# A change to a kernel

A Trainium2 kernel in Tile for eight cores. Each change is traced through the code before it is run; then its result is given, and at the end why.

## The inputs

From the reference program:

~~~python
kernel_name = 'mk_flamingo_gated_d1_seqx_r2_3cc987'
~~~

The reference program's inputs, by name, type and shape, before any split over the cores:

~~~text
x: bfloat16 [8, 512, 1024]
ctx_2048: bfloat16 [8, 512, 1024]
g_xattn: bfloat16 [1]
g_ffn: bfloat16 [1]
L0_xattn_time_decay: bfloat16 [1024]
L0_xattn_time_first: bfloat16 [1024]
L0_ffn_w1: bfloat16 [4096, 1024]
L0_ffn_b1: bfloat16 [4096]
L0_ffn_w2: bfloat16 [1024, 4096]
L0_ffn_b2: bfloat16 [1024]
~~~

## The kernel

This version passes the check below.

~~~python
import math
from contextlib import ExitStack
from concourse import bass, mybir
from concourse.libnrt import PhysicalAddress, get_dma_mask_from_physical, logical_to_physical_core_id
from concourse.masks import make_identity
F = mybir.dt.float32
FR = mybir.dt.float32r
B = mybir.dt.bfloat16
H = mybir.dt.float16
ACT = mybir.ActivationFunctionType
OP = mybir.AluOpType
AX = mybir.AxisListType.X
ENG = mybir.EngineType
EIGHT = ("core_a", "core_b", "hbm")
GROUPS = [list(range(8))]
MAGIC = 1536.0
QMAX = 127.0
C28 = 28.0 * math.log(2.0)
NEG = -1.0e30
def input_shard_spec():
    return {
        "x": (EIGHT, None, None),
        "ctx_2048": (EIGHT, None, None),
        "L0_ffn_w1": (EIGHT, None),
        "L0_ffn_w2": (EIGHT, None),
    }
def kernel(tc, ins, outs):
    nc = tc.nc
    with nc.allow_low_precision(reason="float32r, fp16 and bf16 intermediates"):
        with tc.manual_schedule(engines={ENG.PE, ENG.DVE, ENG.Activation}):
            _body(tc, nc, ins, outs[0])
def _body(tc, nc, ins, out):
    v, s, g, pe, sy = nc.vector, nc.scalar, nc.gpsimd, nc.tensor, nc.sync
    x_in, c_in = ins["x"][0], ins["ctx_2048"][0]
    w1_in, w2_in = ins["L0_ffn_w1"], ins["L0_ffn_w2"]
    with ExitStack() as st:
        P = st.enter_context(tc.sbuf_pool(name="persist", bufs=1))
        PB = st.enter_context(tc.sbuf_pool(name="pb", bufs=2))
        PS = st.enter_context(tc.psum_pool(name="ps", bufs=2))
        def bank(shape, dt, name, tag):
            return PS.tile(shape, dt, name=name, tag=tag)
        st1 = ExitStack()
        S1 = st1.enter_context(tc.sbuf_pool(name="s1", bufs=1, side="right"))
        R1 = st1.enter_context(tc.sbuf_pool(name="r1", bufs=2, side="right"))
        x = S1.tile([128, 4, 1024], B, name="x")
        ctx = S1.tile([128, 4, 1024], B, name="ctx")
        w1x = P.tile([128, 6, 1024], B, name="w1", tag="W1_3")
        w1 = w1x[:, 0:4]
        nD = w1x[:, 4:6].rearrange("p a (b f) -> p (a b) f", f=512)
        w2 = P.tile([128, 4096], B, name="w2")
        pack = P.tile([48, 128], B, name="pack")
        gb = P.tile([128, 2], B, name="gb")
        b2b = P.tile([128, 1024], B, name="b2b")
        for a in (0, 2, 1, 3):
            sy.dma_start(out=x[:, a, :], in_=x_in[a * 128 : (a + 1) * 128, :])
        sy.dma_start(out=gb[:, 0:1], in_=ins["g_xattn"][:].partition_broadcast(128))
        sy.dma_start(out=gb[:, 1:2], in_=ins["g_ffn"][:].partition_broadcast(128))
        sy.dma_start(out=pack[0:32, :], in_=ins["L0_ffn_b1"].rearrange("(a p) -> a p", p=128))
        sy.dma_start(out=pack[32:40, :], in_=ins["L0_xattn_time_decay"].rearrange("(a p) -> a p", p=128))
        sy.dma_start(out=pack[40:48, :], in_=ins["L0_xattn_time_first"].rearrange("(a p) -> a p", p=128))
        sy.dma_start(out=w1[:, 0, :], in_=w1_in[0:128, :])
        sy.dma_start(out=ctx[:], in_=c_in.rearrange("(a p) c -> p a c", p=128))
        sy.dma_start(out=w1[:, 1:4, :], in_=w1_in[128:512, :].rearrange("(a p) c -> p a c", p=128))
        own = (sy.partition_id() // 4) * 2048
        sy.dma_start(out=w2[:, 0:2048], in_=w2_in[:, bass.ds(own, 2048)])
        sy.dma_start(out=w2[:, 2048:4096], in_=w2_in[:, bass.ds(2048 - own, 2048)])
        sy.dma_start(out=b2b[:], in_=ins["L0_ffn_b2"][:].partition_broadcast(128))
        idf = P.tile([128, 128], F, name="idf")
        make_identity(nc, idf[:])
        onf = P.tile([128, 128], F, name="onf")
        g.memset(onf[:], 1.0)
        cst = P.tile([128, 4], F, name="cst")
        g.memset(cst[:, 0:1], MAGIC)
        g.memset(cst[:, 1:2], -0.5)
        g.memset(cst[:, 2:3], -MAGIC)
        g.memset(cst[:, 3:4], 2 * MAGIC)
        idb = P.tile([128, 128], B, name="idb")
        idh = P.tile([128, 128], H, name="idh")
        idn = P.tile([128, 128], H, name="idn")
        idr = P.tile([128, 128], FR, name="idr")
        onr = S1.tile([128, 128], FR, name="onr")
        mnr = S1.tile([128, 128], FR, name="mnr")
        mnb = S1.tile([128, 128], B, name="mnb")
        wrm = S1.tile([128, 512], B, name="wrm")
        v.tensor_copy(idb[:], idf[:])
        v.tensor_copy(idr[:], idf[:])
        v.tensor_copy(idh[:], idf[:])
        v.tensor_scalar(idn[:], idf[:], -1.0, None, OP.mult)
        v.tensor_copy(onr[:], onf[:])
        v.tensor_scalar(mnr[:], onf[:], 1.0 / 1024, None, OP.mult)
        v.tensor_scalar(mnb[:], onf[:], 1.0 / 1024, None, OP.mult)
        v.memset(wrm[:], 0.0)
        dif = S1.tile([128, 129], B, name="dif")
        g.memset(dif[:], 0.0)
        g.affine_select(out=dif[:], in_=dif[:], compare_op=OP.not_equal, fill=1.0, base=0,
                        pattern=[[-1, 129]], channel_multiplier=1)
        g.affine_select(out=dif[:], in_=dif[:], compare_op=OP.not_equal, fill=-1.0, base=1,
                        pattern=[[-1, 129]], channel_multiplier=1)
        S = S1.tile([128, 8, 513], F, name="S")
        g.memset(S[:, :, 0:1], NEG)
        gg = S1.tile([128, 4, 513], F, name="gg")
        g.memset(gg[:, :, 0:1], 0.0)
        def warm(n, tag, after=False, src=wrm):
            if after:
                v.memset(wrm[:, 0:2], 0.0)
            wp = bank([128, 512], F, "wp", tag)
            for i in range(n):
                pe.matmul(wp[:], idb[:], src[:, 0:512], start=True, stop=True, skip_group_check=True)
        th = P.tile([128, 2], F, name="th")
        ngr = S1.tile([128, 128], FR, name="ngr")
        gih = S1.tile([128, 128], H, name="gih")
        s.preload_act_table_set("sigmoid_and_others")
        prm = P.tile([128, 48], F, name="prm")
        b1c, uc = prm[:, 0:32], prm[:, 40:48]
        wc = P.tile([128, 8], F, name="wc")
        ew = P.tile([128, 8], F, name="ew")
        stats = S1.tile([128, 4, 2, 6], F, name="stats")
        mv = S1.tile([128, 4, 2], F, name="mv")
        rs = S1.tile([128, 4], F, name="rs")
        nm = S1.tile([128, 4], F, name="nm")
        xn = S1.tile([128, 4, 1024], FR, name="xn")
        ve = S1.tile([128, 4], F, name="ve")
        def bn(a):
            for j in range(2):
                v.bn_stats(stats[:, a, j, :], x[:, a, j * 512 : (j + 1) * 512])
            v.bn_aggr(mv[:, a, :], stats[:, a].rearrange("p j c -> p (j c)"))
            v.tensor_scalar(ve[:, a : a + 1], mv[:, a, 1:2], 0.0, 1e-5, OP.max, OP.add)
        def rstd(a, n):
            s.activation(rs[:, a : a + n], ve[:, a : a + n], ACT.Ln)
            s.activation(rs[:, a : a + n], rs[:, a : a + n], ACT.Exp, scale=-0.5)
        def nmean(eng, a, n=1):
            eng.scalar_tensor_tensor(nm[:, a : a + n], mv[:, a : a + n, 0], -1.0, rs[:, a : a + n], OP.mult, OP.mult)
        s.activation(xn[:, 2], x[:, 2], ACT.Identity, accum_out=stats[:, 2, 0, 0:1])
        s.activation(xn[:, 2], x[:, 2], ACT.Square, accum_out=stats[:, 2, 0, 1:2])
        bn(0)
        g.tensor_tensor(rs[:, 0:1], ve[:, 0:1], cst[:, 1:2], OP.pow)
        g.tensor_scalar(nm[:, 0:1], mv[:, 0, 0:1], rs[:, 0:1], -1.0, OP.mult, OP.mult)
        g.tensor_scalar(xn[:, 0], x[:, 0], rs[:, 0:1], nm[:, 0:1], OP.mult, OP.add)
        s.activation(th[:], gb[:], ACT.Tanh)
        s.preload_act_table_set("natural_log_exp_and_others")
        bn(1)
        rstd(1, 1)
        v.tensor_scalar(mv[:, 2, 0:1], stats[:, 2, 0, 0:1], 1.0 / 1024, None, OP.mult)
        v.bn_stats(stats[:, 3, 0, :], x[:, 3, 0:512])
        v.tensor_tensor(stats[:, 2, 0, 2:3], mv[:, 2, 0:1], mv[:, 2, 0:1], OP.mult)
        v.bn_stats(stats[:, 3, 1, :], x[:, 3, 512:1024])
        v.scalar_tensor_tensor(mv[:, 2, 1:2], stats[:, 2, 0, 1:2], 1.0 / 1024, stats[:, 2, 0, 2:3], OP.mult, OP.subtract)
        v.bn_aggr(mv[:, 3, :], stats[:, 3].rearrange("p j c -> p (j c)"))
        g.tensor_scalar(nm[:, 1:2], mv[:, 1, 0:1], rs[:, 1:2], -1.0, OP.mult, OP.mult)
        g.tensor_scalar(xn[:, 1], x[:, 1], rs[:, 1:2], nm[:, 1:2], OP.mult, OP.add)
        v.tensor_scalar(ve[:, 2:4], mv[:, 2:4, 1], 0.0, 1e-5, OP.max, OP.add)
        rstd(2, 2)
        pk = bank([128, 48], B, "pk", "st")
        pe.transpose(pk[:], pack[:], idb[0:48, 0:48])
        v.tensor_copy(prm[:], pk[:])
        nmean(v, 2)
        s.activation(xn[:, 2, 0:640], x[:, 2, 0:640], ACT.Identity, bias=nm[:, 2:3], scale=rs[:, 2:3])
        v.tensor_scalar(xn[:, 3], x[:, 3], mv[:, 3, 0:1], rs[:, 3:4], OP.subtract, OP.mult)
        v.tensor_scalar(xn[:, 2, 640:1024], x[:, 2, 640:1024], mv[:, 2, 0:1], rs[:, 2:3], OP.subtract, OP.mult)
        s.activation(wc[:], prm[:, 32:40], ACT.Exp)
        s.activation(ew[:], wc[:], ACT.Exp, scale=-1.0)
        sw = P.tile([128, 4, 2], F, name="sw")
        W1 = [P.tile([128, 8, 8, 128], B, name=f"W1_{a}") for a in range(2)]
        W1 += [P.tile([128, 8, 8, 128], B, name="W1_2"), None]
        sw1a = P.tile([128, 4, 8, 1], F, name="sw1a")
        wq = {}
        def w1_scale(a):
            v.tensor_reduce(sw[:, a, 0:1], w1[:, a, :], AX, OP.max, apply_absolute_value=True)
            v.tensor_scalar(sw[:, a, 0:1], sw[:, a, 0:1], 1.0 / QMAX, 1e-8, OP.mult, OP.max)
            v.reciprocal(sw[:, a, 1:2], sw[:, a, 0:1])
            if a < 2:
                w1_q(a, g)
        def w1_q(a, eng):
            wq[a] = q = PB.tile([128, 1024], H, name="q")
            eng.tensor_scalar(q[:], w1[:, a], sw[:, a, 1:2], MAGIC, OP.mult, OP.add)
        def q_clamp(a):
            v.tensor_scalar(wq[a][:], wq[a][:], MAGIC - QMAX, MAGIC + QMAX, OP.max, OP.min)
        def w1_tr(a, tags):
            q = wq[a]
            ps = [bank([128, 4, 128], F, "tp", tag) for tag in tags]
            for h in range(2):
                single = h == a % 2
                for k in range(4):
                    halves = (h,) if single else (0, 1)
                    for x in halves:
                        pe.matmul(ps[h][:, k], q[:, x * 512 + k * 128 : x * 512 + k * 128 + 128],
                                  idh[:] if single and h == 0 else idn[:],
                                  start=(k == 0 and x == halves[0]), stop=(k == 3 and x == halves[-1]),
                                  skip_group_check=True)
            wq[a] = ps
        def w1_evac(a, act, wt, h):
            cols, offs = ((2, 3), (-MAGIC, 2 * MAGIC)) if a % 2 == 0 else ((3, 0), (2 * MAGIC, MAGIC))
            dst, src = wt[:, 4 * h : 4 * h + 4], wq[a][h][:]
            if act:
                s.activation(dst, src, ACT.Identity, bias=cst[:, cols[h] : cols[h] + 1])
            else:
                v.tensor_scalar(dst, src, offs[h], None, OP.add)
        def q_tr(a, tag):
            tp = bank([128, 8, 128], H, "tp", tag)
            for k in range(8):
                pe.transpose(tp[:, k], wq[a][:, k * 128 : (k + 1) * 128], idh[:])
            wq[a] = tp
        def gather(*parts):
            outs = [dst for dst, src in parts]
            with tc.collective(replica_groups=GROUPS, shared_outs=outs, sems=1) as cc:
                i = 0
                for dst, src in parts:
                    i += cc.remote_dma_broadcast_einops(dst, src, remote_sem=cc.sems[0], repeat="R p f -> S p R f")
                cc.wait_inc(cc.sems[0], i, acquire=outs)
        class Gather:
            def __init__(self, *outs):
                self.outs, self.inc = list(outs), 0
                self.block = tc.collective(replica_groups=GROUPS, shared_outs=self.outs, sems=1)
                self.cc = self.block.__enter__()
            def send(self, dst, src):
                self.inc += self.cc.remote_dma_broadcast_einops(dst, src, remote_sem=self.cc.sems[0],
                                                                repeat="R p f -> S p R f")
            def done(self):
                self.cc.wait_inc(self.cc.sems[0], self.inc, acquire=self.outs)
                self.block.__exit__(None, None, None)
        def q_evac(a, act=False):
            wt = PB.tile([128, 8, 128], B, name="wt")
            if act:
                s.activation(wt[:], wq.pop(a)[:], ACT.Identity, bias=cst[:, 2:3])
            else:
                v.tensor_scalar(wt[:], wq.pop(a)[:], MAGIC, None, OP.subtract)
            return wt
        def W1flat(a):
            return W1[a][:].rearrange("p r k f -> p r (k f)")
        def w1_parts(a, wt):
            return (sw1a[:, a], sw[:, a, 0:1]), (W1flat(a), wt[:].rearrange("p k f -> p (k f)"))
        def emit_k(ps, c, more):
            for a in range(4):
                pe.matmul(ps[:, a * 128 : (a + 1) * 128], xn[:, a, c * 128 : (c + 1) * 128], idr[:],
                          start=(a == 0), stop=(a == 3 and not more), skip_group_check=True)
        nkm = S1.tile([128, 8], F, name="nkm")
        nbs = S1.tile([128, 8], F, name="nbs")
        bg = S1.tile([128, 8], F, name="bg")
        eks, kps = {}, {}
        def kmat(c):
            kps[c] = kp = bank([128, 512], F, "kp", ("k", "k", "st")[c % 3])
            emit_k(kp, c, False)
        def kview(c):
            return xn[:, :, c * 128 : (c + 1) * 128]
        def km(c):
            kp = kps.pop(c)
            v.tensor_reduce(nkm[:, c : c + 1], kp[:], AX, OP.max, negate=True)
            ek = R1.tile([128, 512], F, name="ek", bufs=4)
            s.activation(ek[:], kp[:], ACT.Exp, bias=nkm[:, c : c + 1])
            s.copy(kview(c).bitcast(F), kp[:].rearrange("p (a f) -> p a f", a=4))
            eks[c] = ek
        def sscan(c):
            v.tensor_tensor_scan(S[:, c, 1:513], ew[:, c : c + 1].to_broadcast([128, 512]), eks.pop(c)[:], 0.0,
                                 OP.mult, OP.add)
        def ln(c):
            s.activation(S[:, c, 1:513], S[:, c, 1:513], ACT.Ln, scale=float(2.0**28))
        sss, dvs, xps, dps, pps, sqs, stat, es = {}, {}, {}, {}, {}, {}, {}, {}
        x1 = P.tile([128, 8, 512], FR, name="x1")
        def dpm(c):
            g.tensor_tensor(kview(c).bitcast(F), kview(c).bitcast(F),
                            S[:, c, 0:512].rearrange("p (a f) -> p a f", a=4), OP.subtract)
        def gates(c):
            dp = kview(c).bitcast(F)
            gc = gg[:, c % 4, 1:513].rearrange("p (a f) -> p a f", a=4)
            s.activation(gc, dp, ACT.Sigmoid, bias=bg[:, c : c + 1], scale=-1.0)
            sss[c] = R1.tile([128, 512], F, name="ss", bufs=4)
            s.activation(sss[c][:].rearrange("p (a f) -> p a f", a=4), dp, ACT.Sigmoid, bias=nbs[:, c : c + 1], scale=-1.0)
        def dvm(c):
            dvs[c] = dv = bank([128, 512], F, "dv", "dv")
            for a in range(4):
                n = 129 if a < 3 else 128
                pe.matmul(dv[:, a * 128 : a * 128 + n], ctx[:, a, c * 128 : (c + 1) * 128], dif[:, 0:n],
                          start=(a == 0), stop=(a == 3), skip_group_check=True)
        def xpm(c):
            xps[c] = xp = bank([128, 512], F, "xp", ("xp", "xp", "k", "k")[c % 4])
            n = 0
            for a in range(4):
                for lhs, rhs in ((x, idb), (ctx, gih)):
                    pe.matmul(xp[:, a * 128 : (a + 1) * 128], lhs[:, a, c * 128 : (c + 1) * 128], rhs[:],
                              start=(n == 0), stop=False, skip_group_check=True)
                    n += 1
        def escan(c):
            es[c] = e = R1.tile([128, 512], F, name="e", bufs=3)
            v.tensor_tensor_scan(e[:], gg[:, c % 4, 0:512], dvs.pop(c)[:], 0.0, OP.mult, OP.add)
        def ppm(c):
            pps[c] = pp = R1.tile([128, 512], FR, name="pp")
            eng = g if c in POOL_PP else v
            eng.tensor_tensor(pp[:], es.pop(c)[:], sss.pop(c)[:], OP.mult)
        def xfm(c):
            pe.matmul(xps[c][:], ngr[:], pps.pop(c)[:], start=False, stop=True, skip_group_check=True)
        def x1c(c):
            xp = xps.pop(c)
            sqs[c] = sq = R1.tile([128, 512], B, name="sq", bufs=4)
            s.copy(x1[:, c], xp[:])
            if c in (4, 5, 7):
                s.activation(sq[:], xp[:], ACT.Square)
            elif c == 6:
                v.tensor_tensor(sq[:], x1[:, c].bitcast(F), x1[:, c].bitcast(F), OP.mult)
            else:
                g.tensor_tensor(sq[:], x1[:, c].bitcast(F), x1[:, c].bitcast(F), OP.mult)
        def stats2(c):
            if c == 0:
                stat[0] = bank([128, 512], F, "sm", "st")
                stat[1] = bank([128, 512], F, "sq_ps", "st")
            pe.matmul(stat[0][:], mnr[:], x1[:, c], start=(c == 0), stop=(c == 7), skip_group_check=True)
            pe.matmul(stat[1][:], mnb[:], sqs.pop(c)[:], start=(c == 0), stop=(c == 7), skip_group_check=True)
        POOL_PP = (2, 5)
        v.tensor_scalar(gih[:], idf[:], th[:, 0:1], None, OP.mult)
        v.tensor_scalar(ngr[:], idf[:], th[:, 0:1], -1.0, OP.mult, OP.mult)
        kmat(0)
        kmat(1)
        kmat(2)
        for c in range(8):
            km(c)
            if c + 3 < 8:
                kmat(c + 3)
            if c >= 1:
                sscan(c - 1)
                ln(c - 1)
                dpm(c - 1)
            if c == 2:
                xpm(0)
                dvm(0)
            if c == 3:
                xpm(1)
                dvm(1)
            if c == 6:
                warm(3, "st", True)
        warm(3, "st", True)
        sscan(7)
        ln(7)
        v.scalar_tensor_tensor(nbs[:], uc, C28, nkm[:], OP.add, OP.add)
        v.scalar_tensor_tensor(bg[:], wc[:], C28, nkm[:], OP.add, OP.add)
        v.tensor_scalar(nbs[:], nbs[:], -1.0, None, OP.mult)
        v.tensor_scalar(bg[:], bg[:], -1.0, None, OP.mult)
        warm(8, "st", True)
        w1_scale(0)
        s.preload_act_table_set("sigmoid_and_others")
        dpm(7)
        for i in range(9):
            if i < 8:
                gates(i)
            if 3 <= i < 8:
                x1c(i - 3)
            if i < 8:
                escan(i)
            if 1 <= i < 7:
                dvm(i + 1)
                xpm(i + 1)
            if i in (4, 5):
                stats2(i - 4)
            if i == 7:
                w1_tr(0, ("dv", "dv"))
            if 1 <= i < 9:
                ppm(i - 1)
                xfm(i - 1)
            if i == 1:
                q_clamp(0)
            if i >= 6:
                stats2(i - 4)
        ZT = ("xp", "xp", "dv", "dv", "k", "st", "k", "st")
        zs = {}
        def z_a(c):
            zs[c] = zp = bank([128, 512], F, "zp", ZT[c])
            pe.matmul(zp[:], idr[:], x1[:, c], start=True, stop=False, skip_group_check=True)
        x1c(5)
        wt0 = PB.tile([128, 8, 128], B, name="wt")
        w1_evac(0, False, wt0, 0)
        x1c(6)
        x1c(7)
        w1_evac(0, False, wt0, 1)
        gather(*w1_parts(0, wt0))
        w1_scale(1)
        for c in (5, 6, 7):
            stats2(c)
        z_a(0)
        z_a(1)
        z_a(2)
        z_a(4)
        rst = S1.tile([128, 512], F, name="rst")
        m2 = R1.tile([128, 512], F, name="m2", tag="e", bufs=3)
        nmr = S1.tile([1, 512], FR, name="nmr")
        s.activation(m2[:], stat[0][:], ACT.Square)
        s.preload_act_table_set("natural_log_exp_and_others")
        v.tensor_tensor(rst[:], stat[1][:], m2[:], OP.subtract)
        v.tensor_scalar(rst[:], rst[:], 0.0, 1e-5, OP.max, OP.add)
        v.tensor_scalar(nmr[:], stat[0][0:1, :], -1.0, None, OP.mult)
        q_clamp(1)
        am = S1.tile([128, 8], F, name="am")
        xh = S1.tile([128, 8, 512], F, name="xh", tag="S")
        azs = {}
        def absz(c):
            if c == 3 or c >= 5:
                z_a(c)
            pe.matmul(zs[c][:], onr[0:1, :], nmr[:], start=False, stop=True, skip_group_check=True)
            azs[c] = az = R1.tile([128, 512], F, name="az", tag="ek", bufs=4)
            s.activation(az[:], zs[c][:], ACT.Abs)
        s.activation(rst[:], rst[:], ACT.Ln)
        s.activation(rst[:], rst[:], ACT.Exp, scale=-0.5)
        absz(0)
        absz(1)
        for c in range(8):
            if c >= 2:
                absz(c)
            az = azs.pop(c)
            v.tensor_tensor_reduce(az[:], az[:], rst[:], 1.0, 0.0, OP.mult, OP.max, am[:, c : c + 1])
        z0 = R1.tile([128, 512], F, name="z0", tag="e", bufs=3)
        s.copy(z0[:], zs[4][:])
        zc = {4: z0}
        for c in (7, 6, 5):
            zc[c] = R1.tile([128, 512], F, name="zc", tag="ss", bufs=4)
            s.copy(zc[c][:], zs[c][:])
            g.tensor_tensor(xh[:, c], zc[c][:], rst[:], OP.mult)
        g.tensor_tensor(xh[:, 4], zc[4][:], rst[:], OP.mult)
        def scale_send(cols, name, tag):
            loc = P.tile([128, 1], F, name=name + "l")
            v.tensor_reduce(loc[:], cols, AX, OP.max)
            bp = bank([128, 128], F, "bp", tag)
            pe.matmul(bp[:], loc[:].to_broadcast([128, 128]), idf[:], start=True, stop=True)
            v.tensor_reduce(loc[:], bp[:], AX, OP.max)
            al = P.tile([128, 8, 1], F, name=name + "a")
            gather((al[:], loc[:]))
            return al
        def scale_recv(al, name):
            sc = P.tile([128, 2], F, name=name + "s")
            v.tensor_reduce(sc[:, 0:1], al[:].rearrange("p r f -> p (r f)"), AX, OP.max)
            v.tensor_scalar(sc[:, 0:1], sc[:, 0:1], 1.0 / QMAX, 1e-8, OP.mult, OP.max)
            v.reciprocal(sc[:, 1:2], sc[:, 0:1])
            return sc
        def xhm(c):
            v.tensor_tensor(xh[:, c], zc.get(c, zs[c])[:], rst[:], OP.mult)
        s.preload_act_table_set("gelu_and_others")
        al = scale_send(am[:], "gx", "k")
        w1_tr(1, ("st", "st"))
        warm(6, "k")
        for c in (3, 2):
            zc[c] = R1.tile([128, 512], F, name="zc", tag="ek", bufs=4)
            s.copy(zc[c][:], zs[c][:])
            g.tensor_tensor(xh[:, c], zc[c][:], rst[:], OP.mult)
        xhm(0)
        wt1 = PB.tile([128, 8, 128], B, name="wt")
        w1_evac(1, False, wt1, 0)
        w1_evac(1, True, wt1, 1)
        gather(*w1_parts(1, wt1))
        warm(4, "k")
        sx = scale_recv(al, "gx")
        xq = P.tile([128, 8, 512], B, name="xq")
        ssc = P.tile([128, 2, 4, 8], F, name="ssc")
        def xq_a(eng, c, n):
            t = R1.tile([128, 2, 512], H, name="xq16", tag="ss", bufs=4)[:, 0:n]
            if eng is s:
                s.activation(t, xh[:, c : c + n], ACT.Identity, bias=cst[:, 0:1], scale=sx[:, 1:2])
            else:
                eng.tensor_scalar(t, xh[:, c : c + n], sx[:, 1:2], MAGIC, OP.mult, OP.add)
            return t, c, n
        def xq_b(t, c, n):
            v.tensor_scalar(t, t, MAGIC - QMAX, MAGIC + QMAX, OP.max, OP.min)
        def xq_c(t, c, n):
            v.tensor_scalar(xq[:, c : c + n], t, MAGIC, None, OP.subtract)
        def xq_d(k, t):
            v.tensor_tensor(nD[:, k], xq[:, k + 4], xq[:, k], OP.subtract)
        a7 = xq_a(v, 7, 1)
        a6 = xq_a(s, 6, 1)
        xq_b(*a7)
        xq_c(*a7)
        a4 = xq_a(s, 4, 1)
        xq_b(*a6)
        xq_c(*a6)
        a5 = xq_a(s, 5, 1)
        xhm(1)
        xq_b(*a4)
        xq_c(*a4)
        a0 = xq_a(v, 0, 1)
        a1 = xq_a(s, 1, 1)
        xq_b(*a5)
        xq_c(*a5)
        a3 = xq_a(s, 3, 1)
        a2 = xq_a(s, 2, 1)
        for t in (a0, a1, a3, a2):
            xq_b(*t)
            xq_c(*t)
            xq_d(t[1], t)
        st1.close()
        S2 = st.enter_context(tc.sbuf_pool(name="s2", bufs=1, side="right"))
        R2 = st.enter_context(tc.sbuf_pool(name="r2", bufs=2, side="right"))
        HT = [S2.tile([128, 8, 512], F, name="h0")]
        hm = P.tile([128, 34], F, name="hm")
        HT.append(W1[0][:].rearrange("p r k f -> p r (k f)").bitcast(F))
        TAGS = ("k", "dv", "xp", "st")
        sw2 = P.tile([128, 6], F, name="sw2")
        frow = S2.tile([128, 8, 128], F, name="frow")
        WD = S2.tile([128, 2, 8, 8, 128], B, name="WD", tag="WD")
        WX = S2.tile([128, 2, 8, 8, 128], B, name="WX")
        xb = [S2.tile([128, 1024], B, name=f"xb{a}") for a in range(3)]
        def w2_abs():
            ab = WX[:, 1].rearrange("p r k f -> p (r k f)")
            for a in range(2):
                s.activation(ab[:, a * 2048 : a * 2048 + 2048], w2[:, a * 2048 : a * 2048 + 2048], ACT.Abs)
            return ab
        def w2_max(n):
            v.tensor_tensor(ab[:, 0:n], ab[:, 0:n], ab[:, n : 2 * n], OP.max)
        def w2_scale():
            v.tensor_reduce(sw2[:, 4:5], ab[:, 0:512], AX, OP.max)
            v.tensor_scalar(sw2[:, 4:5], sw2[:, 4:5], 1.0 / QMAX, 1e-8, OP.mult, OP.max)
            v.reciprocal(sw2[:, 5:6], sw2[:, 4:5])
        rows = {}
        def w2_dg():
            rows[0] = dg = P.tile([128, 128], F, name="dg", tag="dg")
            v.tensor_scalar(dg[:], idf[:], sw2[:, 4:5], None, OP.mult)
        def w2_row(tag):
            rows[1] = bp = bank([128, 128], F, "bp", tag)
            pe.matmul(bp[:], onf[:], rows[0][:], start=True, stop=True)
        def w2_row2():
            row = P.tile([128, 128], F, name="row", tag="dg")
            s.copy(row[:], rows[1][:])
            rows[2] = row
        def w2_q(a, eng=s):
            wq[4 + a] = q = PB.tile([128, 1024], H, name="q")
            src = w2[:, a * 1024 : (a + 1) * 1024]
            if eng is s:
                s.activation(q[:], src, ACT.Identity, bias=cst[:, 0:1], scale=sw2[:, 5:6])
            else:
                eng.tensor_scalar(q[:], src, sw2[:, 5:6], MAGIC, OP.mult, OP.add)
        def w2_diff(c):
            v.tensor_tensor(wq[6 + c][:], wq[6 + c][:], wq[4 + c][:], OP.subtract)
        def w2_send(a):
            if a < 2:
                wt, dst = q_evac(4 + a, a == 0), WD[:, a]
            else:
                wt, dst = PB.tile([128, 8, 128], B, name="wt"), WX[:, a - 2]
                s.copy(wt[:], wq.pop(4 + a)[:])
            return dst.rearrange("p r k f -> p r (k f)"), wt[:].rearrange("p k f -> p (k f)")
        def b2s():
            v.tensor_scalar(b2b[:], b2b[:], th[:, 1:2], None, OP.mult)
        xt = {}
        def xbt(n, tag):
            a, j = n // 2, n % 2
            if len(xb) == a:
                xb.append(PB.tile([128, 1024], B, name=f"xb{a}", tag="q"))
            xt[n] = tp = bank([128, 4, 128], FR, "tpx", tag)
            for c in range(4):
                pe.transpose(tp[:, c], x1[:, j * 4 + c, a * 128 : (a + 1) * 128], idr[:])
        def xbc(n, dve=False):
            a, j = n // 2, n % 2
            dst, src = xb[a][:, j * 512 : (j + 1) * 512], xt.pop(n)[:].bitcast(F).rearrange("p c f -> p (c f)")
            if dve:
                v.tensor_copy(dst, src)
            else:
                s.copy(dst, src)
        Y1x, Y6x, Y7x = (R2.tile([128, 4, 256], B, name="yx", tag="h16", bufs=3) for n in range(3))
        WS = WD[:, 1].rearrange("p r k f -> p (r k f)")
        nDc = WS[:, 0:2048].rearrange("p (k f) -> p k f", k=4)
        XS = [[WS[:, 2048 + (4 * b + n) * 512 : 2560 + (4 * b + n) * 512].rearrange("p (k f) -> p k f", k=4)
               for n in range(4)] for b in range(2)]
        pairs = [((0, n), (1, n)) for n in range(4, 8)] + [((1, n), (1, n + 2)) for n in range(2)]
        pairs += [((2, n), (3, n)) for n in range(8)]
        LAST = len(pairs) - 1
        def Bx(k, q):
            return xq[:, 4 * k : 4 * k + 4, q * 256 : (q + 1) * 256]
        def scales(a, n=1):
            v.tensor_scalar(ssc[:, 0, a : a + n], sw1a[:, a : a + n, :, 0], sx[:, 0:1], None, OP.mult)
            v.tensor_scalar(ssc[:, 1, a : a + n], sw1a[:, a : a + n, :, 0], sx[:, 0:1], -1.0, OP.mult, OP.mult)
        def Ax(a, r, h):
            return W1[a][:, r, 4 * h : 4 * h + 4]
        def A00(p):
            (a, r), _ = pairs[p]
            return XS[p % 2][3] if a == 1 else Ax(a, r, 0)
        def nS0(p):
            (a, r), _ = pairs[p]
            return Ax(a, r, 0 if a == 1 else 1)
        ps0 = [bank([128, 512], F, "mm", TAGS[r]) for r in range(4)]
        for n, k in enumerate((7, 6, 4, 5, 0, 1, 3, 2)):
            for r in range(4):
                pe.matmul(ps0[r][:], W1[0][:, r, k, :], (nD if k < 4 else xq)[:, k, :], start=(n == 0), stop=(n == 7))
        def gelu0(r):
            s.activation(HT[0][:, r], ps0[r][:], ACT.Gelu, bias=b1c[:, r * 4 : r * 4 + 1], scale=ssc[:, 1, 0, r : r + 1])
        b01, b10 = {}, {}
        ES = WS[:, 6144:7168].bitcast(F).rearrange("p (n f) -> p n f", n=2)
        def half_mm(ps, lhs, rhs, start, stop):
            for k in range(4):
                pe.matmul(ps[:], lhs[:, k, :], rhs[:, k, :], start=start and k == 0, stop=stop and k == 3,
                          skip_group_check=True)
        def hquad(t, q):
            return HT[t[0]][:, t[1], q * 256 : (q + 1) * 256]
        def hgelu(t, q, src, neg):
            a, r = t
            it = r * 4 + a
            s.activation(hquad(t, q), src, ACT.Gelu, bias=b1c[:, it : it + 1], scale=ssc[:, neg, a, r : r + 1])
        def pair_00(p):
            (a, r), _ = pairs[p]
            v.tensor_tensor(XS[p % 2][3], Ax(a, r, 1), Ax(a, r, 0), OP.subtract)
        def pair_x(p, eng=g):
            (a, r), (b, q) = pairs[p]
            x1_, x6_, x7_, _ = XS[p % 2]
            eng.tensor_tensor(x1_, Ax(b, q, 1), A00(p), OP.subtract)
            eng.tensor_tensor(x6_, x1_, Ax(b, q, 0), OP.subtract)
            eng.tensor_tensor(x7_, x1_, nS0(p), OP.subtract)
        def pair_a(p):
            t0, t1 = pairs[p]
            b01[p] = bank([128, 256], F, "mm", "k")
            b10[p] = bank([128, 256], F, "mm", "dv")
            b11 = bank([128, 256], F, "mm", "xp")
            d = nD if p < 2 else nDc
            half_mm(b01[p], A00(p), d[:, :, 256:512], True, False)
            half_mm(b10[p], Ax(*t1, 1), d[:, :, 0:256], True, False)
            half_mm(b11, XS[p % 2][0], Y1x, True, True)
            e = ES[:, p % 2]
            s.copy(e, b01[p][:])
            v.tensor_tensor(e, e, b10[p][:], OP.add)
            v.tensor_tensor(e, e, b11[:], OP.add)
        def pair_b(p):
            t0, t1 = pairs[p]
            half_mm(b01[p], nS0(p), Bx(1, 1), False, False)
            half_mm(b10[p], Ax(*t1, 0), Bx(0, 0), False, False)
            hgelu(t0, 1, b01[p][:], 1)
            hgelu(t1, 0, b10[p][:], 1)
        def pair_c(p):
            t0, t1 = pairs[p]
            half_mm(b01[p], XS[p % 2][2], Y7x, False, True)
            half_mm(b10[p], XS[p % 2][1], Y6x, False, True)
            v.tensor_tensor(hquad(t0, 0), b01.pop(p)[:], ES[:, p % 2], OP.subtract)
            v.tensor_tensor(hquad(t1, 1), b10.pop(p)[:], ES[:, p % 2], OP.subtract)
        def pair_gelu(p):
            t0, t1 = pairs[p]
            hgelu(t0, 0, hquad(t0, 0), 0)
            hgelu(t1, 1, hquad(t1, 1), 0)
        def hmax(col, src):
            v.tensor_reduce(hm[:, col : col + 1], src, AX, OP.max, apply_absolute_value=True)
        G = {}
        def w1_first():
            W1[3] = P.tile([128, 8, 8, 128], B, name="W1_3", tag="W1_3")
            G[0] = Gather(sw1a[:, 2], W1flat(2), sw1a[:, 3], W1flat(3))
        def w1_more(a):
            wt = PB.tile([128, 8, 128], B, name="wt")
            for h in range(2):
                w1_evac(a, True, wt, h)
            for part in w1_parts(a, wt):
                G[0].send(*part)
        def w2_first():
            G[1] = Gather(frow[:], *(x[:, n].rearrange("p r k f -> p r (k f)") for x, n in ((WD, 0), (WX, 0), (WX, 1))))
        pside = {
            0: lambda: (w1_tr(3, ("st", "st")), w1_more(3), pair_00(4), pair_00(5)),
            1: lambda: w2_max(2048),
            2: lambda: w2_max(1024),
            3: lambda: (w2_max(512), w2_scale(), G[0].done()),
            4: lambda: (scales(2, 2), w2_q(0), hmax(0, HT[0][:, 0])),
            5: lambda: (w2_q(2), q_clamp(4), hmax(1, HT[0][:, 1])),
            6: lambda: (q_clamp(6), w2_diff(0), q_tr(4, "st")),
            7: lambda: (w2_first(), G[1].send(*w2_send(0)), q_tr(6, "st"), w2_dg(), hmax(2, HT[0][:, 2])),
            8: lambda: (G[1].send(*w2_send(2)), w2_q(3, v), q_clamp(7)),
            9: lambda: (w2_row("st"), w2_q(1), hmax(3, HT[0][:, 3])),
            10: lambda: (w2_row2(), G[1].send(frow[:], rows[2][:]), q_clamp(5), w2_diff(1)),
            LAST: lambda: G[1].done(),
        }
        pmid = {
            0: lambda: (v.tensor_copy(nDc, nD), w1_first(), w1_more(2)),
            11: lambda: (q_tr(7, "st"), G[1].send(*w2_send(3))),
        }
        ab = w2_abs()
        scales(0)
        g.tensor_tensor(Y6x[:], Bx(0, 0), Bx(0, 1), OP.add)
        w1_scale(2)
        v.tensor_tensor(Y1x[:], Bx(0, 0), Bx(1, 1), OP.add)
        w1_q(2, v)
        q_clamp(2)
        pair_x(0, v)
        pair_x(1)
        gelu0(0)
        pair_a(0)
        v.tensor_tensor(Y7x[:], Bx(1, 0), Bx(1, 1), OP.add)
        scales(1)
        gelu0(1)
        gelu0(3)
        pair_b(0)
        gelu0(2)
        w1_tr(2, ("st", "st"))
        w1_scale(3)
        w1_q(3, v)
        q_clamp(3)
        for p in range(LAST + 1):
            if p < LAST:
                if p == 5:
                    HT.append(P.tile([128, 8, 512], F, name="h2", tag="W1_1"))
                    HT.append(W1[2][:].rearrange("p r k f -> p r (k f)").bitcast(F))
                pair_a(p + 1)
                if p in pmid:
                    pmid[p]()
            if p:
                t0, t1 = pairs[p - 1]
                pair_gelu(p - 1)
                if p < LAST:
                    hmax(2 + 2 * p, HT[t0[0]][:, t0[1]])
            pair_c(p)
            if p == LAST:
                hmax(2 + 2 * p, HT[t0[0]][:, t0[1]])
                hmax(30, hquad(pairs[p][0], 1))
                hmax(31, hquad(pairs[p][1], 0))
            if p + 2 <= LAST:
                pair_x(p + 2)
            if p < LAST:
                pair_b(p + 1)
            if p:
                hmax(3 + 2 * p, HT[t1[0]][:, t1[1]])
            if p in pside:
                pside[p]()
        pair_gelu(LAST)
        for n in range(4):
            xbt(n, TAGS[(1 + n) % 4])
            xbc(n)
        hmax(32, hquad(pairs[LAST][0], 0))
        hmax(33, hquad(pairs[LAST][1], 1))
        warm(2, "st", src=b2b)
        al2 = scale_send(hm[:], "gh", "k")
        b2s()
        for n in range(4, 8):
            xbt(n, TAGS[(1 + n) % 4])
            xbc(n)
        q_tr(5, "st")
        gather(w2_send(1))
        warm(4, "st", src=b2b)
        sh = scale_recv(al2, "gh")
        V = [HT[a][:].bitcast(B).rearrange("p r (t f) -> p r t f", t=2) for a in range(4)]
        EE = P.tile([128, 4, 4, 128], F, name="EE", tag="w2")
        E = [EE[:, n] for n in range(4)]
        X1 = P.tile([128, 2, 4, 8, 128], B, name="X1", tag="x1")
        pieces = [(0, 512, 512), (1, 512, 512), (2, 0, 512), (3, 0, 512)]
        pieces += [(a, c, 256) for a in (2, 3) for c in (512, 768)] + [(a, c, 256) for a in (0, 1) for c in (0, 256)]
        own_out, evs = {}, {}
        def ev_tile(pool, tag, ns):
            e = pool.tile([128, 8 * sum(pieces[n][2] for n in ns)], B, name="ev", tag=tag)
            at = 0
            for n in ns:
                w = pieces[n][2]
                own_out[n] = e[:, at : at + w]
                evs[n] = e[:, at + w : at + 8 * w].rearrange("p (r f) -> p r f", r=7)
                at += 8 * w
        def A(a, t, k):
            return V[a][:, k * 4 : k * 4 + 4, t, 0:256]
        def Y5(a):
            return V[a][:, 0:4, 0, 256:512]
        def Y2(a):
            return V[a][:, 0:4, 1, 256:512]
        def Y1(a):
            return V[a][:, 4:8, 0, 256:512]
        h16 = {}
        def qa(eng, a, t, k, r0=0, n=4):
            src = HT[a][:, k * 4 + r0 : k * 4 + r0 + n, t * 256 : (t + 1) * 256]
            h16[a, t, k, r0] = d = R2.tile([128, 4, 256], H, name="h16", bufs=3)[:, 0:n]
            if eng is s:
                s.activation(d, src, ACT.Identity, bias=cst[:, 0:1], scale=sh[:, 1:2])
            else:
                v.tensor_scalar(d, src, sh[:, 1:2], MAGIC, OP.mult, OP.add)
        def qb(a, t, k, r0=0, n=4):
            d = h16[a, t, k, r0]
            v.tensor_scalar(d, d, MAGIC - QMAX, MAGIC + QMAX, OP.max, OP.min)
        def qc(a, t, k, r0=0, n=4):
            v.tensor_scalar(A(a, t, k)[:, r0 : r0 + n], h16.pop((a, t, k, r0)), MAGIC, None, OP.subtract)
        KK = [(a, rr) for a in range(4) for rr in range(4)]
        def step(ps, lhs, rhs, j, a, rr, start, stop, cols=slice(0, 4)):
            it = rr * 4 + a
            pe.matmul(ps[:], lhs(a)[:, rr, j * 128 : (j + 1) * 128], rhs(it // 8)[:, cols, it % 8, :],
                      start=start, stop=stop, skip_group_check=True)
        def product(pss, lhs, rhs, start=True, stop=True, js=(0, 1), cols=slice(0, 4), inter=False):
            seq = [(j, kk) for kk in KK for j in js] if inter else [(j, kk) for j in js for kk in KK]
            for j, (a, rr) in seq:
                step(pss[j], lhs, rhs, j, a, rr, start and (a, rr) == (0, 0), stop and (a, rr) == (3, 3), cols)
        def r4(ps):
            return ps[:].rearrange("p (r f) -> p r f", f=128)
        def fin(n, ps, add=None):
            a, h0, w = pieces[n]
            nb, b0 = w // 128, h0 // 128
            fr = frow[:, b0 : b0 + nb, :]
            tmp = PB.tile([128, 4, 128], F, name="tmp", tag="wt")[:, 0:nb]
            o = own_out[n].rearrange("p (r f) -> p r f", f=128)
            xr = xb[a][:, h0 : h0 + w].rearrange("p (r f) -> p r f", f=128)
            if add is not None:
                v.tensor_tensor(tmp, r4(ps), add, OP.add)
                v.tensor_tensor(tmp, tmp, fr, OP.mult)
            else:
                v.tensor_tensor(tmp, r4(ps), fr, OP.mult)
            v.tensor_tensor(o, tmp, xr, OP.add)
        def to_root(cc, sems, ns, first):
            for arm in tc.SwitchCoreId([ENG.Pool, ENG.SP], n=256):
                me = arm.logical % 8
                top = logical_to_physical_core_id(arm.logical - me, arm.node_id_4, trn_type="TRN2")
                if me:
                    pa = PhysicalAddress.from_phys(top, node_id=arm.node_id_4)
                    mask = get_dma_mask_from_physical(int(arm) % 128, top)
                    for n, sem in zip(ns, sems):
                        cc.remote_dma(evs[n][:, me - 1, :], own_out[n], remote_sem=sem,
                                      pid=pa.pnc, routing_id=pa.rid, dma_engine_mask=mask)
                else:
                    if first:
                        cc.wait_entry_barrier(synchronizes=[evs[ns[0]]])
                    senders = [logical_to_physical_core_id(arm.logical + r, arm.node_id_4, trn_type="TRN2")
                               for r in range(1, 8)]
                    total = sum(bin(get_dma_mask_from_physical(p, top)).count("1") for p in senders)
                    for n, sem in zip(ns, sems):
                        a, h0, w = pieces[n]
                        rows = slice(a * 128, (a + 1) * 128)
                        sy.dma_start(out=out[0, rows, h0 : h0 + w], in_=own_out[n])
                        cc.wait_inc(sem, total, acquire=[evs[n]])
                        sy.dma_start(out=out[1:8, rows, h0 : h0 + w].rearrange("r p c -> p r c"), in_=evs[n])
        def pair(tag):
            return [bank([128, 512], F, "mm", tag) for j in range(2)]
        v.memset(X1[:, :, :, 0, 0:1], 0.0)
        for n in range(8):
            g.tensor_tensor(X1[:, n // 4, n % 4], WD[:, n // 4, n % 4], WD[:, n // 4, 4 + n % 4], OP.add)
        qa(v, 0, 0, 0, 0, 1)
        qa(s, 0, 0, 0, 1, 1)
        qb(0, 0, 0, 0, 1)
        qa(s, 0, 0, 0, 2, 2)
        qc(0, 0, 0, 0, 1)
        qb(0, 0, 0, 1, 1)
        qc(0, 0, 0, 1, 1)
        for r0, n in ((2, 2),):
            qb(0, 0, 0, r0, n)
            qc(0, 0, 0, r0, n)
        frow2 = frow[:].rearrange("p r f -> p (r f)")
        for a, r0, n in ((1, 0, 2), (1, 2, 2), (2, 0, 4), (3, 0, 4)):
            qa(s, a, 0, 0, r0, n)
            qb(a, 0, 0, r0, n)
            qc(a, 0, 0, r0, n)
        c3 = pair("k")
        product(c3, lambda a: A(a, 0, 0), lambda c: WX[:, c, 4:8], stop=False, inter=True)
        v.tensor_scalar(frow2, frow2, th[:, 1:2], sh[:, 0:1], OP.mult, OP.mult)
        for a in range(4):
            qa(s, a, 1, 1)
            qb(a, 1, 1)
            qc(a, 1, 1)
        for j in range(2):
            s.copy(E[j], r4(c3[j]))
        c4 = pair("dv")
        product(c4, lambda a: A(a, 1, 1), lambda c: WX[:, c, 0:4], stop=False)
        for n in range(8):
            c, q = n // 4, n % 4
            g.tensor_tensor(WX[:, c, 4 + q], WX[:, c, 4 + q], X1[:, c, q], OP.add)
        for a in range(4):
            v.tensor_tensor(xb[a][:], xb[a][:], b2b[:], OP.add)
            qa(s, a, 0, 1)
            qb(a, 0, 1)
            qc(a, 0, 1)
            v.tensor_tensor(Y5(a), A(a, 0, 0), A(a, 0, 1), OP.add)
        for j in range(2):
            v.tensor_tensor(E[j], E[j], r4(c4[j]), OP.add)
        product(c3, Y5, lambda c: WD[:, c, 4:8], start=False)
        for a in range(4):
            qa(s, a, 1, 0)
            qb(a, 1, 0)
            qc(a, 1, 0)
            v.tensor_tensor(Y2(a), A(a, 1, 0), A(a, 1, 1), OP.add)
        for a in range(4):
            v.tensor_tensor(Y1(a), A(a, 0, 0), A(a, 1, 1), OP.add)
        product(c4, Y2, lambda c: WD[:, c, 0:4], start=False)
        ev_tile(P, "W1_3", (0, 1))
        for j in range(2):
            fin(j, c3[j])
            v.tensor_tensor(E[2 + j], E[j], r4(c3[j]), OP.subtract)
        with tc.collective(replica_groups=GROUPS, shared_outs=[evs[0], evs[1]], sems=3) as cc:
            passed = cc.remote_sem_update_broadcast(cc.sems[2]).ins
            to_root(cc, cc.sems[:2], range(2), False)
            cc.wait_inc(cc.sems[2], passed.remote_sem_inc(), acquire=[evs[0]])
        for n in range(4):
            g.tensor_tensor(WX[:, 0, n], WX[:, 0, n], X1[:, 0, n], OP.add)
        for a in range(4):
            v.tensor_tensor(A(a, 1, 0), A(a, 1, 0), A(a, 0, 0), OP.subtract)
        for a in range(4):
            v.tensor_tensor(A(a, 0, 1), A(a, 0, 1), A(a, 1, 1), OP.subtract)
        c1 = [bank([128, 256], F, "mm", tag) for tag in ("xp", "xp", "st", "st")]
        for n in range(4):
            product({n // 2: c1[n]}, Y1, lambda c: X1[:, c], stop=False, js=(n // 2,),
                    cols=slice(n % 2 * 2, n % 2 * 2 + 2))
        ev_tile(S2, "WD", range(2, 8))
        ev_tile(P, "W1_3", range(8, 12))
        def add1(n):
            e = E[2 + n // 2][:, n % 2 * 2 : n % 2 * 2 + 2]
            v.tensor_tensor(e, e, r4(c1[n]), OP.add)
        fin(2, c4[0])
        add1(0)
        add1(1)
        v.tensor_tensor(E[0], E[0], r4(c4[0]), OP.subtract)
        fin(3, c4[1])
        v.tensor_tensor(E[1], E[1], r4(c4[1]), OP.subtract)
        for n in range(2):
            v.tensor_tensor(WX[:, 1, n], WX[:, 1, n], X1[:, 1, n], OP.add)
        add1(2)
        for n in range(2, 4):
            v.tensor_tensor(WX[:, 1, n], WX[:, 1, n], X1[:, 1, n], OP.add)
        add1(3)
        def scaled(n, a, c):
            v.tensor_tensor(E[n], E[n], frow[:, c : c + 4, :], OP.mult)
            v.tensor_tensor(E[n], E[n], xb[a][:, c * 128 : c * 128 + 512].rearrange("p (r f) -> p r f", f=128), OP.add)
        def half(n, b0, ps, e):
            c = pieces[n][1] // 128
            tmp = PB.tile([128, 4, 128], F, name="tmp", tag="wt")[:, 0:2]
            v.tensor_tensor(tmp, ps, frow[:, c : c + 2, :], OP.mult)
            v.tensor_tensor(own_out[n].rearrange("p (r f) -> p r f", f=128), tmp, e[:, b0 : b0 + 2], OP.add)
        with tc.collective(replica_groups=GROUPS, shared_outs=[evs[n] for n in range(2, 12)], sems=10) as cc:
            to_root(cc, cc.sems[0:2], (2, 3), True)
            scaled(0, 2, 4)
            scaled(1, 3, 4)
            for n in range(4, 8):
                j, b0 = (n - 4) // 2, n % 2 * 2
                product({j: c1[n - 4]}, lambda a: A(a, 1, 0), lambda c: WX[:, c, 4:8], start=False, js=(j,),
                        cols=slice(b0, b0 + 2))
                half(n, b0, r4(c1[n - 4]), E[j])
                if b0:
                    scaled(2 + j, j, 0)
                to_root(cc, cc.sems[n - 2 : n - 1], (n,), False)
            for n in range(8, 12):
                j, b0 = (n - 8) // 2, n % 2 * 2
                ps = bank([128, 256], F, "mm", "k" if n < 10 else "dv")
                product({j: ps}, lambda a: A(a, 0, 1), lambda c: WX[:, c, 0:4], js=(j,), cols=slice(b0, b0 + 2))
                half(n, b0, r4(ps), E[2 + j])
                to_root(cc, cc.sems[n - 2 : n - 1], (n,), False)
~~~

## The check

Each version is built for the chip and then run in the instruction-level simulator with its race detector on. The run must end, and the outputs must be finite and agree with the reference within bounds. A version can fail by a data race, a semaphore race, a deadlock, NaN or inf, wrong values, a read of memory that it has not written, or a refusal by the build. The simulator fills memory that was never written with NaN and refuses most reads of bytes that still belong to an earlier tile. Tile gives a tile its slot at its first write; tiles of one tag take their slots in the order in which the code first writes them, while other ready work may be reordered; a deadlock over slots is found when the kernel is built.

## Change 1, to the kernel above

~~~diff
--- before.py
+++ after.py
@@ -484,7 +484,7 @@
         S2 = st.enter_context(tc.sbuf_pool(name="s2", bufs=1, side="right"))
         R2 = st.enter_context(tc.sbuf_pool(name="r2", bufs=2, side="right"))
         HT = [S2.tile([128, 8, 512], F, name="h0")]
-        hm = P.tile([128, 34], F, name="hm")
+        hm = P.tile([128, 36], F, name="hm")
         HT.append(W1[0][:].rearrange("p r k f -> p r (k f)").bitcast(F))
         TAGS = ("k", "dv", "xp", "st")
         sw2 = P.tile([128, 6], F, name="sw2")
@@ -648,13 +648,15 @@
             6: lambda: (q_clamp(6), w2_diff(0), q_tr(4, "st")),
             7: lambda: (w2_first(), G[1].send(*w2_send(0)), q_tr(6, "st"), w2_dg(), hmax(2, HT[0][:, 2])),
             8: lambda: (G[1].send(*w2_send(2)), w2_q(3, v), q_clamp(7)),
-            9: lambda: (w2_row("st"), w2_q(1), hmax(3, HT[0][:, 3])),
-            10: lambda: (w2_row2(), G[1].send(frow[:], rows[2][:]), q_clamp(5), w2_diff(1)),
+            9: lambda: (w2_row("st"), w2_q(1, v), q_clamp(5)),
+            10: lambda: (w2_row2(), G[1].send(frow[:], rows[2][:]), w2_diff(1)),
+            11: lambda: G[1].send(*w2_send(3)),
+            12: lambda: (hmax(34, hquad(pairs[12][0], 1)), hmax(35, hquad(pairs[12][1], 0)), hmax(3, HT[0][:, 3])),
             LAST: lambda: G[1].done(),
         }
         pmid = {
             0: lambda: (v.tensor_copy(nDc, nD), w1_first(), w1_more(2)),
-            11: lambda: (q_tr(7, "st"), G[1].send(*w2_send(3))),
+            11: lambda: q_tr(7, "st"),
         }
         ab = w2_abs()
         scales(0)
@@ -690,16 +692,14 @@
                 pair_gelu(p - 1)
                 if p < LAST:
                     hmax(2 + 2 * p, HT[t0[0]][:, t0[1]])
+            if p == LAST:
+                hmax(30, hquad(pairs[p][0], 1))
             pair_c(p)
-            if p == LAST:
-                hmax(2 + 2 * p, HT[t0[0]][:, t0[1]])
-                hmax(30, hquad(pairs[p][0], 1))
-                hmax(31, hquad(pairs[p][1], 0))
             if p + 2 <= LAST:
                 pair_x(p + 2)
             if p < LAST:
                 pair_b(p + 1)
-            if p:
+            if p and p < LAST:
                 hmax(3 + 2 * p, HT[t1[0]][:, t1[1]])
             if p in pside:
                 pside[p]()
@@ -707,8 +707,12 @@
         for n in range(4):
             xbt(n, TAGS[(1 + n) % 4])
             xbc(n)
-        hmax(32, hquad(pairs[LAST][0], 0))
-        hmax(33, hquad(pairs[LAST][1], 1))
+        l0, l1 = pairs[LAST]
+        hmax(31, hquad(l1, 0))
+        hmax(28, hquad(pairs[LAST - 1][0], 0))
+        hmax(29, hquad(pairs[LAST - 1][1], 1))
+        hmax(32, hquad(l0, 0))
+        hmax(33, hquad(l1, 1))
         warm(2, "st", src=b2b)
         al2 = scale_send(hm[:], "gh", "k")
         b2s()
@@ -716,7 +720,6 @@
             xbt(n, TAGS[(1 + n) % 4])
             xbc(n)
         q_tr(5, "st")
-        gather(w2_send(1))
         warm(4, "st", src=b2b)
         sh = scale_recv(al2, "gh")
         V = [HT[a][:].bitcast(B).rearrange("p r (t f) -> p r t f", t=2) for a in range(4)]
@@ -816,6 +819,7 @@
         for r0, n in ((2, 2),):
             qb(0, 0, 0, r0, n)
             qc(0, 0, 0, r0, n)
+        gather(w2_send(1))
         frow2 = frow[:].rearrange("p r f -> p (r f)")
         for a, r0, n in ((1, 0, 2), (1, 2, 2), (2, 0, 4), (3, 0, 4)):
             qa(s, a, 0, 0, r0, n)
~~~

### Trace

1. The diff, hunk by hunk.
- `hm` grows from 34 to 36 fp32 columns, 8 bytes per partition.
- `pside[9]`: `w2_q(1)` moves to the Vector engine, `q_clamp(5)` moves here from `pside[10]`, and `hmax(3, ...)` leaves.
- `pside[10]` loses `q_clamp(5)`. `pside[11]` is new and holds `G[1].send(*w2_send(3))`, taken from `pmid[11]`. `pside[12]` is new and holds hmax columns 34, 35 and 3. `pmid[11]` keeps only `q_tr(7, "st")`.
- In the pair loop, column 30 moves before `pair_c(p)`. Columns 28 and 31 leave the loop, and column 29 is suppressed for `p == LAST`.
- After the loop come columns 31, 28, 29, 32 and 33, over quads of `pairs[13]` and `pairs[12]`.
- `gather(w2_send(1))` moves from just after `q_tr(5, "st")` to after the first `qa/qb/qc` group. It touches PB tag `wt`, one "st" bank, `WD[:, 1]` and a collective.

2. Is every `hm` column written before `scale_send(hm[:], "gh", "k")` reduces all 36? `pairs` has 4 + 2 + 8 = 14 entries, so LAST = 13. Columns 0, 1, 2 come from `pside` 4, 5 and 7; column 3 now comes from `pside[12]`. The loop with p = 1..12 gives 2+2p = 4, 6, ..., 26 and 3+2p = 5, 7, ..., 27. Column 30 is written at p = 13, and 31, 28, 29, 32, 33 after the loop. Columns 34 and 35 come from `pside[12]`. All 36 are present.

3. Do those columns cover the right final values? Pair 12 formerly had both whole tiles in 28 and 29. Now 34 is quad (t0, 1), 35 is (t1, 0), 28 is (t0, 0) and 29 is (t1, 1): four quads, complete. The quads of 34 and 35 are written by `pair_b(12)`, issued at p = 11, before `pside[12]`. Those of 28 and 29 are finished by `pair_gelu(12)` at p = 13. Column 30 reads (pairs[13] t0, 1), written by `pair_b(13)` at p = 12. Columns 32 and 33 follow `pair_gelu(LAST)`. The maxima are complete.

4. Does the `q` ring still turn? The tag has two slots, and the order is q4, q6, q7, q5, then the fourth `xb`. q5 at `pside[9]` reuses q6's slot, last read by `q_tr(6, "st")` at `pside[7]`. `q_clamp(5)` now follows `w2_q(1, v)` directly, and `w2_diff(1)`, `wq[7] - wq[5]`, follows at p = 10, after `q_clamp(7)` at p = 8. `w2_q` with `eng` v computes mult by `sw2[:, 5:6]` and add of MAGIC into fp16, the same affine as the activation, with SBUF operands. This place holds.

5. Does moving `w2_send(3)` disturb "st"? `q_tr(7, "st")` at `pmid[11]` sets `wq[7]` to the bank, and `pside[11]` pops it in the same trip. Between them `pair_gelu`, `pair_c`, `pair_x` and `pair_b` take no "st" bank. The send still precedes `G[1].done()` at p = 13, so `self.inc` includes it.

6. "st" and `wt` around the moved gather: `xbt(6)` takes "st" (TAGS[7 % 4]), `q_tr(5, "st")` the other slot, and `warm(4, "st", src=b2b)` takes `xbt(6)`'s slot after `xbc(6)` read it. The bank of `q_tr(5)` stays live until `q_evac(5)`; the next "st" request is `c1`, far later. The `wt` tile is also taken before the first `tmp` in `fin`. No slot cycle appears.

7. What does the moved gather produce, and who reads it in between? `w2_send(1)` has `a < 2`, so its destination is `WD[:, 1]`. The lines the move has crossed include

 `for n in range(8):`
 `g.tensor_tensor(X1[:, n // 4, n % 4], WD[:, n // 4, n % 4], WD[:, n // 4, 4 + n % 4], OP.add)`

 That loop stands after `v.memset(X1[...])` and before `qa(v, 0, 0, 0, 0, 1)`. The gather now stands after the `qc(0, 0, 0, r0, n)` that ends this group. In program order the loop therefore comes first, and dependencies follow program order. The gather becomes a later writer that waits for these reads, not their producer.

8. Run the loop. For n = 0..3 the reads are `WD[:, 0, 0..7]`, filled by `G[1]` and acquired at `G[1].done()`; these are good. For n = 4 the reads are `WD[:, 1, 0]` and `WD[:, 1, 4]`; n = 5 reads rows 1 and 5; n = 6 rows 2 and 6; n = 7 rows 3 and 7.

9. What is in `WD[:, 1]` then? `WS` flattens it to 8192 bf16 elements. `nDc` is 0 to 2047. `XS` runs from 2048 to 2048 + 8*512 = 6144. `ES` is 6144 to 7167. Each row holds 8*128 = 1024 elements, so rows 0–1 hold `nDc`, rows 2–5 hold `XS`, row 6 holds `ES`, and row 7 (7168 to 8191) has no view over it.

10. Does anything else write row 7 before the loop? `w2_first` names only `(WD, 0), (WX, 0), (WX, 1)` as outputs besides `frow`. `ab` lies in `WX[:, 1]`. The moved gather is the only writer of `WD[:, 1, 7]`. So at n = 7 the Pool engine reads bytes that tile `WD` never received. `WD` sits in pool `s2` on the right side, opened after `st1.close()`, so those bytes hold either the NaN fill or the remains of an `s1`/`r1` tile. Either is a read of unwritten or foreign data.

11. Could the earlier n = 4..6 fail first in another class? They read scratch already written in the same tile, so they are legal reads with wrong content. Row 6 is fp32 `ES` seen as bf16, whose low halves can form NaN or infinity patterns, but that depends on data. Were the run to go on, `X1[:, 1]` would feed `WX[:, 1, 4 + q]` and product `c1`, giving wrong or NaN outputs.

12. Is it schedule-dependent? Pool work may be reordered, but the read precedes the gather's write in the traced order, so the write must wait for it. No schedule supplies row 7 in time.

13. Weighing: the hmax, `q` and "st" changes are sound. The certain fault is the `X1` sum over `WD[:, 1]` ahead of its gather. Its n = 7 trip reads row 7, which no instruction has written. The forecast is a refused or flagged read of unwritten or stale memory, with NaN in the outputs as the second possibility and wrong values as the third.

Verdict before the run: it reads memory that it has not written, or goes out of bounds (chance of passing: 3 in 100).

### Result

The version produced NaN or inf.

~~~text
concourse.bass_interp.WorkerFailure: Worker process crashed during simulation: 1 (exit code 1), 2 (exit code 1), 3 (exit code 1), 4 (exit code 1), 5 (exit code 1), 6 (exit code 1), 7 (exit code 1), 8 (exit code 1)
Worker 1 raised bass_rust.NonfiniteError: WD_789 has 30 nonfinite elements, 0.02288818359375%
(The other workers' errors are in this exception's `raised`, and on stderr.)
~~~

## Why change 1 failed

Another version passed the same check. Against the failing version:

~~~diff
--- before.py
+++ after.py
@@ -650,8 +650,8 @@
             8: lambda: (G[1].send(*w2_send(2)), w2_q(3, v), q_clamp(7)),
             9: lambda: (w2_row("st"), w2_q(1, v), q_clamp(5)),
             10: lambda: (w2_row2(), G[1].send(frow[:], rows[2][:]), w2_diff(1)),
-            11: lambda: G[1].send(*w2_send(3)),
-            12: lambda: (hmax(34, hquad(pairs[12][0], 1)), hmax(35, hquad(pairs[12][1], 0)), hmax(3, HT[0][:, 3])),
+            11: lambda: (G[1].send(*w2_send(3)), hmax(3, HT[0][:, 3]),
+                         hmax(34, hquad(pairs[12][0], 1)), hmax(35, hquad(pairs[12][1], 0))),
             LAST: lambda: G[1].done(),
         }
         pmid = {
@@ -692,8 +692,6 @@
                 pair_gelu(p - 1)
                 if p < LAST:
                     hmax(2 + 2 * p, HT[t0[0]][:, t0[1]])
-            if p == LAST:
-                hmax(30, hquad(pairs[p][0], 1))
             pair_c(p)
             if p + 2 <= LAST:
                 pair_x(p + 2)
@@ -708,6 +706,7 @@
             xbt(n, TAGS[(1 + n) % 4])
             xbc(n)
         l0, l1 = pairs[LAST]
+        hmax(30, hquad(l0, 1))
         hmax(31, hquad(l1, 0))
         hmax(28, hquad(pairs[LAST - 1][0], 0))
         hmax(29, hquad(pairs[LAST - 1][1], 1))
@@ -715,12 +714,10 @@
         hmax(33, hquad(l1, 1))
         warm(2, "st", src=b2b)
         al2 = scale_send(hm[:], "gh", "k")
-        b2s()
         for n in range(4, 8):
             xbt(n, TAGS[(1 + n) % 4])
-            xbc(n)
+            xbc(n, n == 6)
         q_tr(5, "st")
-        warm(4, "st", src=b2b)
         sh = scale_recv(al2, "gh")
         V = [HT[a][:].bitcast(B).rearrange("p r (t f) -> p r t f", t=2) for a in range(4)]
         EE = P.tile([128, 4, 4, 128], F, name="EE", tag="w2")
@@ -807,8 +804,10 @@
         def pair(tag):
             return [bank([128, 512], F, "mm", tag) for j in range(2)]
         v.memset(X1[:, :, :, 0, 0:1], 0.0)
-        for n in range(8):
-            g.tensor_tensor(X1[:, n // 4, n % 4], WD[:, n // 4, n % 4], WD[:, n // 4, 4 + n % 4], OP.add)
+        def x1m(c):
+            for n in range(4):
+                g.tensor_tensor(X1[:, c, n], WD[:, c, n], WD[:, c, 4 + n], OP.add)
+        x1m(0)
         qa(v, 0, 0, 0, 0, 1)
         qa(s, 0, 0, 0, 1, 1)
         qb(0, 0, 0, 0, 1)
@@ -820,6 +819,8 @@
             qb(0, 0, 0, r0, n)
             qc(0, 0, 0, r0, n)
         gather(w2_send(1))
+        x1m(1)
+        b2s()
         frow2 = frow[:].rearrange("p r f -> p (r f)")
         for a, r0, n in ((1, 0, 2), (1, 2, 2), (2, 0, 4), (3, 0, 4)):
             qa(s, a, 0, 0, r0, n)
~~~

Change 1 moves `gather(w2_send(1))`, the only writer of the real `WD[:, 1]`, below the loop that reads it: `g.tensor_tensor(X1[:, n // 4, n % 4], WD[:, n // 4, n % 4], WD[:, n // 4, 4 + n % 4], OP.add)`. Tile takes dependencies in program order, so the gather becomes a later writer that waits for these reads. At n = 4 to 7 the loop therefore reads pair scratch, and at n = 7 also row 7, which nothing has written.

The message fits one row: 30 / 131072 = 0.02288818359375%, and 128 × 8 × 128 = 131072. Rows 0–5 hold bf16 differences (`nDc`, `XS`). Row 6 is `ES`, fp32 words now read as bf16, whose low halves can have an all-ones exponent. So the pair is likely n = 6 reading row 6, although the message names only the tile. A never-written row 7 would be refused as unwritten memory, or as an earlier tile's bytes; 30 nonfinite elements of a row fit neither, and n = 7 comes later in the code.

The repair's `x1m(0)` before the gather and `x1m(1)` after it restore the order; this cures the fault. In the starting kernel the gather stood before the loop.

The rule comes from the code: a consumer must follow the gather that fills its operand. On a chip the same order would put scratch into `X1[:, 1]`, then into `WX[:, 1, 4 + q]` and the products, so the result would be harmed too.

The trace in hindsight. The moved gather and the stale `WD[:, 1]` were found, but the wrong trip and class were ranked first: step 13 put "a refused or flagged read of unwritten or stale memory" above NaN. The report is nonfinite values, 30 of 131072, likely row 6 at n = 6, which precedes row 7 at n = 7.

Steps 7 to 9 decided it: the crossed loop, the trips and the row map (rows 0–1 `nDc`, 2–5 `XS`, 6 `ES`) all recount correctly. Step 11 held the mechanism, "low halves can form NaN or infinity patterns", and left it to the data; the result settles that doubt. Its answer that the trips n = 4 to 6 are "legal reads with wrong content" was the false step: the check also refuses nonfinite values in bytes that were written. What row 7 would have raised was not run. The hm, `q` and "st" steps recount correctly. No second fault was named.

To carry over. When a gather is moved later, list every reader of its destination that it crosses, and in trip order check what scratch views, and of what dtype, those bytes hold: fp32 scratch read as bf16 can turn nonfinite before an unwritten row is reached.
